# A change to a kernel

A Trainium2 kernel in Tile. Each change is traced through the code before it is run; then its result is given, and at the end why.

## The inputs

From the reference program:

~~~python
kernel_name = 'mk_conv_seq_d1_conv_nhwc128_f3ea0d'
~~~

The reference program's inputs, by name, type and shape:

~~~text
x: float32 [2, 256, 128, 128]
L0_conv_ln_t_w: float32 [128]
L0_conv_ln_t_b: float32 [128]
L0_conv_t_wi: float32 [384, 128]
L0_conv_t_bi: float32 [384]
L0_conv_t_wo: float32 [128, 128]
L0_conv_t_bo: float32 [128]
L0_conv_ln_f_w: float32 [128]
L0_conv_ln_f_b: float32 [128]
L0_conv_f_wi: float32 [384, 128]
L0_conv_f_bi: float32 [384]
L0_conv_f_wo: float32 [128, 128]
L0_conv_f_bo: float32 [128]
L0_conv_ln_n_w: float32 [128]
L0_conv_ln_n_b: float32 [128]
L0_conv_w1: float32 [512, 128]
L0_conv_b1: float32 [512]
L0_conv_w2: float32 [128, 512]
L0_conv_b2: float32 [128]
~~~

## The kernel

This version passes the check below. Parts that the changes do not touch are left out, as marked.

~~~python
import math
from contextlib import ExitStack
import concourse.bass as bass
import concourse.tile as tile
from concourse import mybir
from concourse.masks import make_identity
from concourse._compat import with_exitstack
F32 = mybir.dt.float32
BF16 = mybir.dt.bfloat16
I32 = mybir.dt.int32
AF = mybir.ActivationFunctionType
ALU = mybir.AluOpType
AX = mybir.AxisListType
PSUM = bass.MemoryType.PSUM
DRAM = bass.MemoryType.DRAM
P = 128
H = 4
D = 32
BAND = 16
EPS = 1e-5
NEG = -1e38
NT = 4
GA = 8
GB = 16
RUN = 32
SAFE = 30.0
LARGE = 1e20
EXP_SET = "natural_log_exp_and_others"
class Consts:
    pass
def load_constants(ctx, tc, x, t_wiT, t_woT, f_wiT, f_woT, w1T, w2T, cols, rows):
    nc = tc.nc
    B, T, FB, C = x.shape
    k = Consts()
    k.NI = w1T.shape[1] // P
    const = ctx.enter_context(tc.tile_pool(name="const", bufs=1))
    k.const = const
    k.cols = const.tile([P, 16], F32, name="cols_sb")
    nc.sync.dma_start(k.cols, cols)
    k.rows = const.tile([P, 3, C], F32, name="rows_sb")
    for i in range(3):
        nc.sync.dma_start(k.rows[:, i, :], rows[i : i + 1, :].partition_broadcast(P).squeeze(1))
    def weight(src, n, name):
        t = const.tile([P, n], F32, name=name)
        nc.scalar.dma_start(t, src)
        return t
    k.wiT = (weight(t_wiT, 3 * C, "t_wiT_sb"), weight(f_wiT, 3 * C, "f_wiT_sb"))
    k.woT = (weight(t_woT, C, "t_woT_sb"), weight(f_woT, C, "f_woT_sb"))
    k.w1T = weight(w1T, k.NI * P, "w1T_sb")
    k.w2T = const.tile([P, k.NI, C], F32, name="w2T_sb")
    nc.scalar.dma_start(k.w2T, w2T.rearrange("(j p) c -> p j c", p=P))
    k.ident = const.tile([P, P], F32, name="ident")
    make_identity(nc, k.ident)
    k.mhalf = const.tile([P, NT], F32, name="mhalf")
    nc.vector.memset(k.mhalf, -0.5)
    dram = ctx.enter_context(tc.tile_pool(name="dram", bufs=1, space=DRAM))
    k.x1 = [dram.tile([T, FB, C], F32, name=f"x1_{b}") for b in range(B)]
    return k
def shifted_path(tc, k, x, out):
    nc = tc.nc
    B, T, FB, C = x.shape
    NI = k.NI
    NC_T = T // P
    scale = 1.0 / math.sqrt(D)
    with ExitStack() as ctx:
        gconst = ctx.enter_context(tc.tile_pool(name="gconst", bufs=1))
        xpool = ctx.enter_context(tc.tile_pool(name="gx", bufs=3))
        work = ctx.enter_context(tc.tile_pool(name="gwork", bufs=3))
        small = ctx.enter_context(tc.tile_pool(name="gsmall", bufs=6))
        ps_s = ctx.enter_context(tc.tile_pool(name="gps_s", bufs=2, space=PSUM))
        ps = ctx.enter_context(tc.tile_pool(name="gps", bufs=4, space=PSUM))
        ident_b = gconst.tile([P, P], BF16, name="ident_b")
        nc.vector.tensor_copy(ident_b, k.ident)
        mask_t = gconst.tile([P, 3, P], BF16, name="mask_t")
        nc.gpsimd.memset(mask_t, 0.0)
# ... lines 76 to 80 left out
        mask_f = gconst.tile([P, NT, P], BF16, name="mask_f")
# ... lines 82 to 88 left out
        for i in (2, 7):
            t = gconst.tile([P, 1], F32, name=f"bqs{i}")
            nc.vector.tensor_scalar_mul(t, k.cols[:, i : i + 1], scale)
            bqs.append(t)
        def col(i):
            return k.cols[:, i : i + 1]
        def norm_transposed(src, w_col, b_col):
            stats = small.tile([P, NT, 6], F32, name="stats")
            mv = small.tile([P, NT, 2], F32, name="mv")
            for i in range(NT):
                nc.vector.bn_stats(stats[:, i, :], src(i))
                nc.vector.bn_aggr(mv[:, i, :], stats[:, i, :])
            rstd = small.tile([P, NT], F32, name="rstd")
            nc.gpsimd.tensor_scalar(rstd, mv[:, :, 1], EPS, None, ALU.add)
            nc.gpsimd.tensor_tensor(rstd, rstd, k.mhalf, ALU.pow)
            xh = work.tile([P, NT, C], F32, name="xh")
            xp = ps.tile([P, NT * P], F32, name="xp", tag="ps")
# ... lines 106 to 110 left out
            xnT = work.tile([P, NT * P], F32, name="xnT")
            nc.scalar.activation(xnT, xp, AF.Identity, bias=col(b_col), scale=col(w_col))
            return xnT
        def attention(src, dst, which, banks, mask, exp_after):
# ... lines 115 to 117 left out
            qp = ps.tile([P, NT * P], F32, name="qp", tag="ps")
            nc.tensor.matmul(qp, wi[:, 0:C], xnT, start=True, stop=True)
            qT = work.tile([P, NT * P], F32, name="qT")
            nc.scalar.activation(qT, qp, AF.Identity, bias=bqs[which], scale=scale)
            kp = ps.tile([P, NT * P], F32, name="kp", tag="ps")
            nc.tensor.matmul(kp, wi[:, C : 2 * C], xnT, start=True, stop=True)
            kT = work.tile([P, NT * P], F32, name="kT")
            nc.scalar.activation(kT, kp, AF.Identity, bias=col(c0 + 3), scale=1.0)
            vp = ps.tile([P, NT, C], F32, name="vp", tag="ps")
# ... lines 127 to 130 left out
            v = work.tile([P, NT, C], F32, name="v")
            nc.vector.tensor_copy(v, vp)
            pT = {}
            for bi, (rows_, _) in enumerate(banks):
                nb = sum(len(ks) for _, _, ks in rows_)
                nr = len(rows_)
                for hp in range(H // 2):
                    sp = ps_s.tile([P, 2, 512], F32, name="sp")
# ... lines 139 to 152 left out
                    nmax = small.tile([P, 2, nr], F32, name="nmax")
# ... lines 154 to 164 left out
                    p = work.tile([P, 2, nb * P], F32, name="p", tag="p")
                    rsum = small.tile([P, 2, nr], F32, name="rsum")
# ... lines 167 to 191 left out
                    for j in range(2):
                        tp = ps.tile([P, 512], F32, name="tp", tag="ps")
# ... lines 194 to 197 left out
                        t = work.tile([P, nb * P], F32, name="pT", tag="pT", bufs=6)
# ... lines 199 to 203 left out
            op = ps.tile([P, NT * P], F32, name="op", tag="ps")
# ... lines 205 to 214 left out
            oT = work.tile([P, NT * P], F32, name="oT")
            nc.scalar.activation(oT, op, AF.Identity, bias=col(c0 + 4), scale=1.0)
            yp = ps.tile([P, NT, C], F32, name="yp", tag="ps")
# ... lines 218 to 222 left out
        def order_act(ins, after):
            if after is not None:
                tc.add_manual_dep(
                    ins.ins, after.name,
                    mybir.DependencyInfo(mybir.DependencyClass.NoSync, mybir.DependencyReason.DATA),
                    reason="activation tables",
                )
# ... lines 230 to 234 left out
        for b in range(B):
            xv = x[b].rearrange("(o p) f c -> p o f c", p=P)
            x1v = k.x1[b].rearrange("(o p) f c -> p o f c", p=P)
            for f0 in range(0, FB, GA):
                xt = xpool.tile([P, GA, NC_T, C], F32, name="xt", tag="x")
                for o in range(NC_T):
                    nc.sync.dma_start(xt[:, :, o, :], xv[:, o, f0 : f0 + GA, :])
                for g in range(0, GA, seq_per):
                    cur = xt[:, g : g + seq_per].rearrange("p f o c -> p (f o) c")
                    rd = work.tile([P, NT, C], F32, name="rd")
# ... lines 245 to 254 left out
        for b in range(B):
            x1v = k.x1[b].rearrange("t f c -> f t c")
            outv = out[b].rearrange("t f c -> f t c")
            for t0 in range(0, T, GB):
                xt = xpool.tile([P, GB, C], F32, name="xb", tag="x")
                nc.sync.dma_start(xt, x1v[:, t0 : t0 + GB, :])
                x2 = xpool.tile([P, GB, C], F32, name="x2", tag="x2", bufs=2)
# ... lines 262 to 270 left out
                for g in range(0, GB, NT):
                    cur = x2[:, g : g + NT, :]
                    xnT = norm_transposed(lambda i: cur[:, i, :], 10, 11)
                    hT = work.tile([P, NI, NT * P], F32, name="hT", bufs=2)
                    for j in range(NI):
                        hp_ = ps.tile([P, NT * P], F32, name="hp", tag="ps")
# ... lines 277 to 280 left out
                    res = work.tile([P, NT, C], F32, name="res")
                    nc.gpsimd.tensor_tensor(
                        res, cur, k.rows[:, 2:3, :].to_broadcast([P, NT, C]), ALU.add
                    )
                    zp = ps.tile([P, NT, C], F32, name="zp", tag="ps")
                    for i in range(NT):
                        for j in range(NI):
                            nc.tensor.matmul(
                                zp[:, i], hT[:, j, i * P : (i + 1) * P], k.w2T[:, j, :],
                                start=(j == 0), stop=(j == NI - 1),
                            )
                    nc.vector.tensor_tensor(res, zp, res, ALU.add)
                    nc.sync.dma_start(outv[:, t0 + g : t0 + g + NT, :], res)
def fold(tc, k):
    nc = tc.nc
    const = k.const
    C = P
    scale = 1.0 / math.sqrt(D)
    def col(i):
        return k.cols[:, i : i + 1]
    k.ones = const.tile([P, P], F32, name="ones")
    nc.vector.memset(k.ones, 1.0)
    k.wf, k.wn, k.bq, k.orow = [], [], [], []
    tests = const.tile([P, 6], F32, name="tests")
    with tc.tile_pool(name="foldp", bufs=2) as fp, tc.tile_pool(name="foldps", bufs=1, space=PSUM) as pp:
        for a in range(2):
            c0 = 5 * a
            wi, wo = k.wiT[a], k.woT[a]
            bp = pp.tile([P, 2], F32, name="bp")
            nc.tensor.matmul(bp[:, 0:1], wi[:, 0:C], col(c0 + 1), start=True, stop=True)
            nc.tensor.matmul(bp[:, 1:2], wi[:, 2 * C : 3 * C], col(c0 + 1), start=True, stop=True)
            bq = const.tile([P, 1], F32, name=f"bq{a}")
            nc.vector.tensor_scalar(bq, bp[:, 0:1], col(c0 + 2), scale, ALU.add, ALU.mult)
            bv = fp.tile([P, 1], F32, name="bv")
            nc.vector.tensor_tensor(bv, bp[:, 1:2], col(c0 + 4), ALU.add)
            wf = const.tile([P, 3 * C], F32, name=f"wf{a}")
            nc.vector.tensor_scalar(wf[:, 0:C], wi[:, 0:C], col(c0), scale, ALU.mult, ALU.mult)
            nc.vector.tensor_scalar(wf[:, C : 3 * C], wi[:, C : 3 * C], col(c0), None, ALU.mult)
            wn = const.tile([P, C], F32, name=f"wn{a}")
            nc.vector.tensor_scalar(wn, wo, -1.0, None, ALU.mult)
            bvb = fp.tile([P, P], F32, name="bvb")
            nc.vector.tensor_scalar(bvb, k.ones, bv, None, ALU.mult)
            op = pp.tile([P, C], F32, name="op")
            nc.tensor.matmul(op, bvb, wo, start=True, stop=True)
            orow = const.tile([P, C], F32, name=f"orow{a}")
            nc.vector.tensor_tensor(orow, op, k.rows[:, a, :], ALU.add)
            brp = pp.tile([1, P], F32, name="brp")
            nc.tensor.matmul(brp, bq, k.ident, start=True, stop=True)
            br = fp.tile([1, P], F32, name="br")
            nc.vector.tensor_copy(br, brp)
            gq = pp.tile([P, P], F32, name="gq")
            nc.tensor.matmul(gq, wf[:, 0:C], wf[:, 0:C], start=True, stop=False)
            nc.tensor.matmul(gq, br, br, start=False, stop=True)
            gk = pp.tile([P, P], F32, name="gk")
            nc.tensor.matmul(gk, wf[:, C : 2 * C], wf[:, C : 2 * C], start=True, stop=True)
            gs = fp.tile([P, P], F32, name="gs")
            nc.vector.tensor_copy(gs, gq)
            nc.vector.tensor_tensor(gs, gk, gs, ALU.mult)
            for h in range(H):
                r = slice(h * D, (h + 1) * D)
                nc.vector.tensor_reduce(tests[r, 3 * a : 3 * a + 1], gs[r, r], AX.X, ALU.add)
            for j, w in ((1, wf[:, 2 * C : 3 * C]), (2, wo)):
                sq = fp.tile([P, P], F32, name="sq")
                nc.vector.tensor_tensor(sq, w, w, ALU.mult)
                nc.vector.tensor_reduce(tests[:, 3 * a + j : 3 * a + j + 1], sq, AX.X, ALU.add)
            k.wf.append(wf)
            k.wn.append(wn)
            k.bq.append(bq)
            k.orow.append(orow)
        b1p = pp.tile([P, k.NI], F32, name="b1p")
# ... lines 351 to 354 left out
        k.b1 = const.tile([P, k.NI], F32, name="b1")
        nc.vector.tensor_tensor(k.b1, b1p, k.cols[:, 12 : 12 + k.NI], ALU.add)
        k.w1f = const.tile([P, k.NI * P], F32, name="w1f")
        nc.vector.tensor_scalar(k.w1f, k.w1T, col(10), None, ALU.mult)
        tp = pp.tile([P, 6], F32, name="tp")
        nc.tensor.matmul(tp, k.ones, tests, start=True, stop=True)
        ok = fp.tile([P, 6], F32, name="ok")
        for a in range(2):
            nc.vector.tensor_scalar(
                ok[:, 3 * a : 3 * a + 1], tp[:, 3 * a : 3 * a + 1], SAFE * SAFE / (C * (C + 1)), None, ALU.is_le
            )
            nc.vector.tensor_scalar(
                ok[:, 3 * a + 1 : 3 * a + 3], tp[:, 3 * a + 1 : 3 * a + 3], LARGE, None, ALU.is_le
            )
        allok = fp.tile([P, 1], F32, name="allok")
        nc.vector.tensor_reduce(allok, ok, AX.X, ALU.min)
        flag = const.tile([P, 1], I32, name="flag")
        nc.vector.tensor_copy(flag, allok)
    return nc.values_load(flag[0:1, 0:1], min_val=0, max_val=1)
class Group:
    def __init__(self, path, src, dst, before=None, store=None):
        self.path, self.src, self.dst = path, src, dst
        self.before, self.store = before, store
    def load(self):
        if self.before is not None:
            self.before()
    def bias(self):
        pass
    def statistics(self):
        path, vector = self.path, self.path.vector
        self.mv = path.small.tile([P, NT, 2], F32, name="mv")
        stats = path.small.tile([P, NT, 6], F32, name="stats")
        for i in range(NT):
            vector.bn_stats(stats[:, i, :], self.src()[:, i, :])
        for i in range(NT):
            vector.bn_aggr(self.mv[:, i, :], stats[:, i, :])
    def root(self):
        path, gpsimd = self.path, self.path.gpsimd
        self.rstd = path.small.tile([P, NT], F32, name="rstd")
        gpsimd.tensor_scalar(self.rstd, self.mv[:, :, 1], EPS, None, ALU.add)
        gpsimd.tensor_tensor(self.rstd, self.rstd, path.k.mhalf, ALU.pow)
    def normalize(self):
        path, vector = self.path, self.path.vector
        self.xh = path.work.tile([P, NT, P], F32, name="xh", bufs=4)
        for i in range(NT):
            vector.tensor_scalar(
                self.xh[:, i, :], self.src()[:, i, :], self.mv[:, i, 0:1], self.rstd[:, i : i + 1],
                ALU.subtract, ALU.mult,
            )
    def transpose(self):
        path = self.path
        self.xp = path.bank([P, NT * P], "xp")
        for i in range(NT):
            path.tensor.transpose(self.xp[:, i * P : (i + 1) * P], self.xh[:, i, :], path.k.ident)
    def take_transposed(self):
        path = self.path
        self.xnT = path.work.tile([P, NT * P], F32, name="xnT")
        path.scalar.copy(self.xnT, self.xp)
    def first_half(self):
        pass
    def first_function(self):
        pass
    def first_mask(self):
        pass
    def second_half(self):
        pass
    def second_function(self):
        pass
    def second_mask(self):
        pass
    def last_sum(self):
        pass
    def queries_keys(self):
        pass
    def take_query(self):
        pass
    def take_key(self):
        pass
    def values(self):
        pass
    def take_values(self):
        pass
    def weigh(self):
        pass
    def invert(self):
        pass
    def divide(self):
        pass
    def output(self):
        pass
    def finish(self):
        pass
class Attention(Group):
    which = None
    def bias(self):
        self.dst_tile()
        self.path.gpsimd.tensor_tensor(
            self.dst(), self.src(), self.path.k.orow[self.which].unsqueeze(1).to_broadcast([P, NT, P]), ALU.add
        )
    def dst_tile(self):
        pass
    def queries_keys(self):
        path = self.path
        wf = path.k.wf[self.which]
        self.qp = path.bank([P, NT * P], "qp")
        path.tensor.matmul(self.qp, wf[:, 0:P], self.xnT, start=True, stop=True)
        self.kp = path.bank([P, NT * P], "kp")
        path.tensor.matmul(self.kp, wf[:, P : 2 * P], self.xnT, start=True, stop=True)
    def take_query(self):
        path = self.path
        self.qT = path.work.tile([P, NT * P], F32, name="qT")
        path.scalar.activation(self.qT, self.qp, AF.Identity, bias=path.k.bq[self.which], scale=1.0)
    def take_key(self):
        path = self.path
        self.kT = path.work.tile([P, NT * P], F32, name="kT")
        path.vector.tensor_copy(self.kT, self.kp)
    def values(self):
        path = self.path
        wv = path.k.wf[self.which][:, 2 * P : 3 * P]
        self.vp = path.bank([P, NT, P], "vp")
        for i in range(NT):
            path.tensor.matmul(self.vp[:, i], self.xnT[:, i * P : (i + 1) * P], wv, start=True, stop=True)
    def take_values(self):
        path = self.path
        self.v = path.work.tile([P, NT, P], F32, name="v")
        path.scalar.copy(self.v, self.vp)
    def invert(self):
        path = self.path
        ln = path.work.tile([P, NT * P], F32, name="ln", bufs=2)
        path.scalar.activation(ln, self.rp, AF.Ln)
        self.r0 = path.work.tile([P, NT * P], F32, name="r0", bufs=2)
        path.scalar.activation(self.r0, ln, AF.Exp, scale=-1.0)
    def divide(self):
        path, vector = self.path, self.path.vector
        t = path.work.tile([P, NT * P], F32, name="t", bufs=2)
        vector.tensor_tensor(t, self.rp, self.r0, ALU.mult)
        u = path.work.tile([P, NT * P], F32, name="u", bufs=2)
        vector.tensor_tensor(u, self.op, self.r0, ALU.mult)
        self.oT = path.work.tile([P, NT * P], F32, name="oT", bufs=2)
        vector.scalar_tensor_tensor(self.oT, t, 2.0, u, ALU.subtract, ALU.mult)
    def output(self):
        path = self.path
        self.yp = path.bank([P, NT, P], "yp")
        for i in range(NT):
            path.tensor.matmul(
                self.yp[:, i], self.oT[:, i * P : (i + 1) * P], path.k.wn[self.which], start=True, stop=True
            )
    def finish(self):
        self.path.vector.tensor_tensor(self.dst(), self.yp, self.dst(), ALU.add)
        if self.store is not None:
            self.store(self.dst())
def rows_of(h):
    return slice(h * D, (h + 1) * D)
class OverTime(Attention):
    which = 0
    W = 3 * P
    def dst_tile(self):
        rd = self.path.work.tile([P, NT, P], F32, name="rd", bufs=5)
        self.dst = lambda: rd
    def scores(self, s):
        path = self.path
        W, a = self.W, 2 * s * P
        self.sp = [path.bank([P, W], "sp") for h in range(H)]
        for h in range(H):
            r = rows_of(h)
            path.tensor.matmul(
                self.sp[h][:, 0 : 2 * P], self.kT[r, a : a + P], self.qT[r, a : a + 2 * P], start=True, stop=True
            )
        for h in range(H):
            r = rows_of(h)
            path.tensor.matmul(
                self.sp[h][:, 2 * P : W], self.kT[r, a + P : a + 2 * P], self.qT[r, a + P : a + 2 * P],
                start=True, stop=True,
            )
    def weights(self, s):
        path = self.path
        for h in range(H):
            path.scalar.activation(self.p[:, s, h, 0 : self.W], self.sp[h], AF.Exp)
    def mask(self, s):
        path = self.path
        for n in (2, 0):
            blk = self.block(s, n)
            path.gpsimd.affine_select(
                out=blk, in_=blk, compare_op=ALU.is_ge, fill=path.zero, base=0,
                pattern=[[0, H], [1, P]], channel_multiplier=-1,
            )
    def block(self, s, n):
        return self.p[:, s, :, n * P : (n + 1) * P]
    def add(self, engine, s):
        engine.tensor_tensor(self.block(s, 3), self.block(s, 1), self.block(s, 2), ALU.add)
    def first_half(self):
        self.p = self.path.work.tile([P, 2, H, self.W + P], F32, name="pt", tag="p", bufs=2)
        self.scores(0)
    def first_function(self):
        self.weights(0)
    def first_mask(self):
        self.mask(0)
        self.add(self.path.gpsimd, 0)
    def second_half(self):
        self.scores(1)
    def second_function(self):
        self.weights(1)
    def second_mask(self):
        self.mask(1)
    def last_sum(self):
        self.add(self.path.vector, 1)
    def weigh(self):
        path = self.path
        p, v, W = self.p, self.v, self.W
        rp = path.bank([P, 2, 2 * P], "rp")
        sums = p.rearrange("p s h (n q) -> p s h n q", q=P)[:, :, :, 0:4:3, :]
        for h in range(H):
            path.tensor.matmul(rp[rows_of(h), :, :], path.k.ones[:, 0:D], sums[:, :, h], start=True, stop=True)
        op = path.bank([P, 2, 2 * P], "op")
        for s in range(2):
            for h in range(H):
                r = rows_of(h)
                path.tensor.matmul(op[r, s, :], v[:, 2 * s, r], p[:, s, h, 0 : 2 * P], start=True, stop=False)
            for h in range(H):
                r = rows_of(h)
                path.tensor.matmul(
                    op[r, s, P : 2 * P], v[:, 2 * s + 1, r], p[:, s, h, 2 * P : W], start=False, stop=True
                )
        self.op = op.rearrange("p s q -> p (s q)")
        self.rp = rp.rearrange("p s q -> p (s q)")
class OverBands(Attention):
    which = 1
    by_vector = 1
    def scores(self, heads):
        path = self.path
        self.sp = {h: path.bank([P, NT * P], "sp") for h in heads}
        for i in range(NT):
            c = slice(i * P, (i + 1) * P)
            for h in heads:
                r = rows_of(h)
                path.tensor.matmul(self.sp[h][:, c], self.kT[r, c], self.qT[r, c], start=True, stop=True)
    def first_function(self):
        for h in range(H):
            self.path.scalar.activation(self.p[:, h].rearrange("p i q -> p (i q)"), self.sp[h], AF.Exp)
    def first_mask(self):
        path = self.path
        for h in range(H - self.by_vector):
            blk = self.p[:, h]
            for s in (1, -1):
                path.gpsimd.affine_select(
                    out=blk, in_=blk, compare_op=ALU.is_ge, fill=path.zero, base=BAND,
                    pattern=[[0, NT], [-s, P]], channel_multiplier=s,
                )
    def second_mask(self):
        path = self.path
        for h in range(H - self.by_vector, H):
            blk = self.p[:, h]
            path.vector.tensor_tensor(blk, blk, path.band.unsqueeze(1).to_broadcast([P, NT, P]), ALU.mult)
    def take_key(self):
        path = self.path
        self.kT = path.work.tile([P, NT * P], F32, name="kT")
        path.scalar.copy(self.kT, self.kp)
    def first_half(self):
        self.p = self.path.work.tile([P, H, NT, P], F32, name="pf", tag="p", bufs=2)
        self.scores(range(H))
    def weigh(self):
        path = self.path
        self.rp = path.bank([P, NT * P], "rp")
        for h in range(H):
            path.tensor.matmul(
                self.rp[rows_of(h), :], path.k.ones[:, 0:D], self.p[:, h].rearrange("p i q -> p (i q)"),
                start=True, stop=True,
            )
        self.op = path.bank([P, NT * P], "op")
        for i in range(NT):
            c = slice(i * P, (i + 1) * P)
            for h in range(H):
                r = rows_of(h)
                path.tensor.matmul(self.op[r, c], self.v[:, i, r], self.p[:, h, i, :], start=True, stop=True)
class FeedForward(Group):
    def bias(self):
        path = self.path
        self.res = path.work.tile([P, NT, P], F32, name="res")
        path.gpsimd.tensor_tensor(
            self.res, self.src(), path.k.rows[:, 2:3, :].to_broadcast([P, NT, P]), ALU.add
        )
    def hidden(self, js):
        path = self.path
        for j in js:
            self.hp[j] = path.bank([P, NT * P], "hp")
            path.tensor.matmul(self.hp[j], path.k.w1f[:, j * P : (j + 1) * P], self.xnT, start=True, stop=True)
    def gelus(self, js):
        path = self.path
        for j in js:
            path.scalar.activation(self.hT[:, j, :], self.hp[j], AF.Gelu, bias=path.k.b1[:, j : j + 1], scale=1.0)
    def first_half(self):
        self.hp = {}
        self.hT = self.path.work.tile([P, self.path.k.NI, NT * P], F32, name="hT")
        self.hidden((0, 1))
    def first_function(self):
        self.gelus((0, 1))
    def second_half(self):
        self.hidden((2, 3))
    def second_function(self):
        self.gelus((2, 3))
    def weigh(self):
        path, NI = self.path, self.path.k.NI
        self.zp = path.bank([P, NT, P], "zp")
        for i in range(NT):
            for j in range(NI):
                path.tensor.matmul(
                    self.zp[:, i], self.hT[:, j, i * P : (i + 1) * P], path.k.w2T[:, j, :],
                    start=(j == 0), stop=(j == NI - 1),
                )
    def divide(self):
        self.path.vector.tensor_tensor(self.res, self.zp, self.res, ALU.add)
        self.store(self.res)
class InOrder:
    def __init__(self, tc, engine):
        self.tc, self.engine = tc, engine
    def __getattr__(self, name):
        emit = getattr(self.engine, name)
        def pinned(*args, **kwargs):
            return self.tc.keep_in_program_order(emit(*args, **kwargs))
        return pinned
class BoundedPath:
    def __init__(self, ctx, tc, k):
        self.tc, self.nc, self.k = tc, tc.nc, k
        self.xpool = ctx.enter_context(tc.tile_pool(name="xpool", bufs=3))
        self.work = ctx.enter_context(tc.tile_pool(name="work", bufs=3))
        self.small = ctx.enter_context(tc.tile_pool(name="small", bufs=6))
        self.ps = ctx.enter_context(tc.tile_pool(name="ps", bufs=8, space=PSUM))
        self.tensor, self.vector = InOrder(tc, tc.nc.tensor), InOrder(tc, tc.nc.vector)
        self.scalar, self.gpsimd = InOrder(tc, tc.nc.scalar), InOrder(tc, tc.nc.gpsimd)
        self.zero = 0.0
        once = ctx.enter_context(tc.tile_pool(name="once", bufs=1))
        self.band = once.tile([P, P], F32, name="band")
        tc.nc.gpsimd.memset(self.band, 1.0)
        for s in (1, -1):
            tc.nc.gpsimd.affine_select(
                out=self.band, in_=self.band, compare_op=ALU.is_ge, fill=0.0, base=BAND,
                pattern=[[-s, P]], channel_multiplier=s,
            )
    def bank(self, shape, name):
        return self.ps.tile(shape, F32, name=name, tag="ps")
    def groups(self, x, out):
        nc, k = self.nc, self.k
        B, T, FB, C = x.shape
        NC_T = T // P
        S = NT // NC_T
        for b in range(B):
            xv = x[b].rearrange("(o p) f c -> p o f c", p=P)
            x1v = k.x1[b].rearrange("(o p) f c -> p o f c", p=P)
            for f0 in range(0, FB, GA):
                held = {}
                def load(f0=f0, xv=xv, held=held):
                    held["x"] = self.xpool.tile([P, GA, NC_T, C], F32, name="xt", tag="x")
                    for o in range(NC_T):
                        nc.sync.dma_start(held["x"][:, :, o, :], xv[:, o, f0 : f0 + GA, :])
                for g in range(0, GA, S):
                    def src(g=g, held=held):
                        return held["x"][:, g : g + S].rearrange("p f o c -> p (f o) c")
                    def store(t, f=f0 + g, x1v=x1v):
                        for o in range(NC_T):
                            nc.sync.dma_start(
                                x1v[:, o, f : f + S, :],
                                t.rearrange("p (f o) c -> p f o c", o=NC_T)[:, :, o, :],
                            )
                    yield OverTime(self, src, None, load if g == 0 else None, store)
        for b in range(B):
            x1v = k.x1[b].rearrange("t f c -> f t c")
            outv = out[b].rearrange("t f c -> f t c")
            for r0 in range(0, T, RUN):
                run = []
                for t0 in range(r0, r0 + RUN, GB):
                    held = {}
                    def load(t0=t0, x1v=x1v, held=held):
                        held["x"] = self.xpool.tile([P, GB, C], F32, name="xb", tag="x")
                        nc.sync.dma_start(held["x"], x1v[:, t0 : t0 + GB, :])
                        held["x2"] = self.xpool.tile([P, GB, C], F32, name="x2", tag="x2", bufs=2 * RUN // GB)
                    def part(name, g, held=held):
                        return lambda: held[name][:, g : g + NT, :]
                    def store(t, g, outv=outv):
                        nc.sync.dma_start(outv[:, g : g + NT, :], t)
                    run += [(t0 + g, part("x", g), part("x2", g), None if g else load, store) for g in range(0, GB, NT)]
                for i, (_, x_, x2, load, _) in enumerate(run):
                    g = OverBands(self, x_, x2, load)
                    if i == len(run) - 1:
                        g.by_vector = 2
                    yield g
                for g, _, x2, _, store in run:
                    yield FeedForward(self, x2, None, None, lambda t, g=g, store=store: store(t, g))
    def run(self, x, out):
        groups = list(self.groups(x, out))
        def do(n, *names):
            if 0 <= n < len(groups):
                for name in names:
                    getattr(groups[n], name)()
        def at(n, kind):
            return 0 <= n < len(groups) and isinstance(groups[n], kind)
        self.scalar.preload_act_table_set(EXP_SET)
        for n in range(-10, len(groups) + 2):
            feeds = [at(n - 2 + i, FeedForward) for i in range(5)]
            bands = [at(n - 2 + i, OverBands) for i in range(5)]
            do(n + 10, "load")
            do(n + 3, "statistics")
            if bands[2] and feeds[1]:
                self.scalar.preload_act_table_set(EXP_SET)
            do(n, "first_half", "first_function", "first_mask")
            do(n + 2, "normalize")
            do(n + 3, "root")
            if bands[2]:
                do(n, "second_mask")
            if feeds[2] and feeds[3]:
                do(n + 1, "transpose", "take_transposed")
            do(n - 1, "weigh")
            if not feeds[1]:
                do(n - 1, "invert")
            if bands[2]:
                do(n - 2, "output", "finish")
            do(n - 1, "divide")
            if feeds[3] and not feeds[2]:
                do(n + 1, "transpose", "take_transposed")
            do(n, "second_half", "second_function")
            if not bands[2]:
                do(n, "second_mask", "bias")
                if at(n + RUN // NT, OverBands):
                    do(n + RUN // NT, "bias")
                do(n - 2, "output", "finish")
            do(n + 1, "queries_keys", "take_query", "take_key", "values", "take_values")
            do(n, "last_sum")
            if at(n + 2, Attention):
                do(n + 2, "transpose", "take_transposed")
def bounded_path(tc, k, x, out):
    with ExitStack() as ctx:
        BoundedPath(ctx, tc, k).run(x, out)
@with_exitstack
def conv_seq_kernel(
    ctx: ExitStack,
    tc: tile.TileContext,
    x: bass.AP,
# ... lines 791 to 796 left out
    cols: bass.AP,
    rows: bass.AP,
    out: bass.AP,
):
    k = load_constants(ctx, tc, x, t_wiT, t_woT, f_wiT, f_woT, w1T, w2T, cols, rows)
    bounded = fold(tc, k)
    with tc.If(bounded > 0) as cmp:
# ... lines 804 to 806 left out
def kernel(**inputs):
    import numpy as np
    import concourse.bacc as bacc
    from concourse.bass_utils import run_bass_kernel_spmd
    a = {k.removeprefix("L0_conv_"): np.asarray(v) for k, v in inputs.items()}
    C = a["x"].shape[-1]
    columns = []
    for k in ("t", "f"):
        columns += [a[f"ln_{k}_w"], a[f"ln_{k}_b"], *a[f"{k}_bi"].reshape(3, C)]
    columns += [a["ln_n_w"], a["ln_n_b"], *a["b1"].reshape(-1, C)]
    arrays = {
        "x": a["x"],
# ... lines 819 to 824 left out
        "cols": np.stack(columns, axis=1),
        "rows": np.stack([a["t_bo"], a["f_bo"], a["b2"]]),
    }
    arrays = {f"in_{k}": np.ascontiguousarray(v) for k, v in arrays.items()}
    nc = bacc.Bacc("TRN2", target_bir_lowering=False, num_devices=1)
    args = [
        nc.dram_tensor(k, v.shape, mybir.dt.from_np(v.dtype), kind="ExternalInput").ap()
        for k, v in arrays.items()
    ]
    args.append(nc.dram_tensor("out", a["x"].shape, F32, kind="ExternalOutput").ap())
    with tile.TileContext(nc, schedule_with_timeline_sim=True) as tc:
        conv_seq_kernel(tc, *args)
    r = run_bass_kernel_spmd(nc, [arrays], core_ids=[0])
    return r.results[0]["out"]
~~~

## The check

Each version is built for the chip and then run in the instruction-level simulator with its race detector on. The run must end, and the outputs must be finite and agree with the reference within bounds. A version can fail by a data race, a semaphore race, a deadlock, NaN or inf, wrong values, a read of memory that it has not written, or a refusal by the build. The simulator fills memory that was never written with NaN and refuses most reads of bytes that still belong to an earlier tile. Tile gives a tile its slot at its first write; tiles of one tag take their slots in the order in which the code first writes them, while other ready work may be reordered; a deadlock over slots is found when the kernel is built.

## Change 1, to the kernel above

~~~diff
--- before.py
+++ after.py
@@ -1,5 +1,6 @@
 import math
 from contextlib import ExitStack
+from functools import partial
 import concourse.bass as bass
 import concourse.tile as tile
 from concourse import mybir
@@ -371,6 +372,10 @@
         flag = const.tile([P, 1], I32, name="flag")
         nc.vector.tensor_copy(flag, allok)
     return nc.values_load(flag[0:1, 0:1], min_val=0, max_val=1)
+def by_rows(t):
+    return t.rearrange("p (t i q) -> p i t q", i=NT, q=D)
+def by_tile(t):
+    return t.rearrange("p (i t q) -> p i t q", i=NT, q=D)
 class Group:
     def __init__(self, path, src, dst, before=None, store=None):
         self.path, self.src, self.dst = path, src, dst
@@ -395,21 +400,25 @@
         gpsimd.tensor_tensor(self.rstd, self.rstd, path.k.mhalf, ALU.pow)
     def normalize(self):
         path, vector = self.path, self.path.vector
-        self.xh = path.work.tile([P, NT, P], F32, name="xh", bufs=4)
+        self.xh = path.work.tile([P, NT, P], F32, name="xh", bufs=2)
         for i in range(NT):
             vector.tensor_scalar(
                 self.xh[:, i, :], self.src()[:, i, :], self.mv[:, i, 0:1], self.rstd[:, i : i + 1],
                 ALU.subtract, ALU.mult,
             )
-    def transpose(self):
-        path = self.path
-        self.xp = path.bank([P, NT * P], "xp")
+    def turn(self):
+        path = self.path
+        z = path.work.tile([P, H, P], F32, name="z", bufs=2)
+        path.vector.transpose(
+            z.rearrange("p c (t q) -> p c t q", q=D), self.xh.rearrange("p t (c q) -> p c t q", q=D)
+        )
+        self.turned = path.dram.tile([H, D, NT, P], F32, name="turned")
         for i in range(NT):
-            path.tensor.transpose(self.xp[:, i * P : (i + 1) * P], self.xh[:, i, :], path.k.ident)
-    def take_transposed(self):
+            path.nc.sync.dma_start(self.turned[:, :, i, :].rearrange("c a x -> a c x"), z[rows_of(i)])
+    def fetch(self):
         path = self.path
         self.xnT = path.work.tile([P, NT * P], F32, name="xnT")
-        path.scalar.copy(self.xnT, self.xp)
+        path.nc.sync.dma_start(self.xnT, self.turned.rearrange("c a i x -> (c a) (i x)"))
     def first_half(self):
         pass
     def first_function(self):
@@ -447,12 +456,9 @@
 class Attention(Group):
     which = None
     def bias(self):
-        self.dst_tile()
         self.path.gpsimd.tensor_tensor(
             self.dst(), self.src(), self.path.k.orow[self.which].unsqueeze(1).to_broadcast([P, NT, P]), ALU.add
         )
-    def dst_tile(self):
-        pass
     def queries_keys(self):
         path = self.path
         wf = path.k.wf[self.which]
@@ -467,7 +473,7 @@
     def take_key(self):
         path = self.path
         self.kT = path.work.tile([P, NT * P], F32, name="kT")
-        path.vector.tensor_copy(self.kT, self.kp)
+        path.scalar.copy(self.kT, self.kp)
     def values(self):
         path = self.path
         wv = path.k.wf[self.which][:, 2 * P : 3 * P]
@@ -487,9 +493,9 @@
     def divide(self):
         path, vector = self.path, self.path.vector
         t = path.work.tile([P, NT * P], F32, name="t", bufs=2)
-        vector.tensor_tensor(t, self.rp, self.r0, ALU.mult)
+        vector.tensor_tensor(by_rows(t), by_tile(self.rp), by_tile(self.r0), ALU.mult)
         u = path.work.tile([P, NT * P], F32, name="u", bufs=2)
-        vector.tensor_tensor(u, self.op, self.r0, ALU.mult)
+        vector.tensor_tensor(by_rows(u), by_tile(self.op), by_tile(self.r0), ALU.mult)
         self.oT = path.work.tile([P, NT * P], F32, name="oT", bufs=2)
         vector.scalar_tensor_tensor(self.oT, t, 2.0, u, ALU.subtract, ALU.mult)
     def output(self):
@@ -502,15 +508,12 @@
     def finish(self):
         self.path.vector.tensor_tensor(self.dst(), self.yp, self.dst(), ALU.add)
         if self.store is not None:
-            self.store(self.dst())
+            self.store()
 def rows_of(h):
     return slice(h * D, (h + 1) * D)
 class OverTime(Attention):
     which = 0
     W = 3 * P
-    def dst_tile(self):
-        rd = self.path.work.tile([P, NT, P], F32, name="rd", bufs=5)
-        self.dst = lambda: rd
     def scores(self, s):
         path = self.path
         W, a = self.W, 2 * s * P
@@ -605,10 +608,6 @@
         for h in range(H - self.by_vector, H):
             blk = self.p[:, h]
             path.vector.tensor_tensor(blk, blk, path.band.unsqueeze(1).to_broadcast([P, NT, P]), ALU.mult)
-    def take_key(self):
-        path = self.path
-        self.kT = path.work.tile([P, NT * P], F32, name="kT")
-        path.scalar.copy(self.kT, self.kp)
     def first_half(self):
         self.p = self.path.work.tile([P, H, NT, P], F32, name="pf", tag="p", bufs=2)
         self.scores(range(H))
@@ -629,9 +628,8 @@
 class FeedForward(Group):
     def bias(self):
         path = self.path
-        self.res = path.work.tile([P, NT, P], F32, name="res")
         path.gpsimd.tensor_tensor(
-            self.res, self.src(), path.k.rows[:, 2:3, :].to_broadcast([P, NT, P]), ALU.add
+            self.dst(), self.src(), path.k.rows[:, 2:3, :].to_broadcast([P, NT, P]), ALU.add
         )
     def hidden(self, js):
         path = self.path
@@ -641,7 +639,10 @@
     def gelus(self, js):
         path = self.path
         for j in js:
-            path.scalar.activation(self.hT[:, j, :], self.hp[j], AF.Gelu, bias=path.k.b1[:, j : j + 1], scale=1.0)
+            path.scalar.activation(
+                by_rows(self.hT[:, j, :]), by_tile(self.hp[j]), AF.Gelu,
+                bias=path.k.b1[:, j : j + 1], scale=1.0,
+            )
     def first_half(self):
         self.hp = {}
         self.hT = self.path.work.tile([P, self.path.k.NI, NT * P], F32, name="hT")
@@ -662,8 +663,8 @@
                     start=(j == 0), stop=(j == NI - 1),
                 )
     def divide(self):
-        self.path.vector.tensor_tensor(self.res, self.zp, self.res, ALU.add)
-        self.store(self.res)
+        self.path.vector.tensor_tensor(self.dst(), self.zp, self.dst(), ALU.add)
+        self.store()
 class InOrder:
     def __init__(self, tc, engine):
         self.tc, self.engine = tc, engine
@@ -681,6 +682,7 @@
         self.ps = ctx.enter_context(tc.tile_pool(name="ps", bufs=8, space=PSUM))
         self.tensor, self.vector = InOrder(tc, tc.nc.tensor), InOrder(tc, tc.nc.vector)
         self.scalar, self.gpsimd = InOrder(tc, tc.nc.scalar), InOrder(tc, tc.nc.gpsimd)
+        self.dram = ctx.enter_context(tc.tile_pool(name="turns", bufs=3, space=DRAM))
         self.zero = 0.0
         once = ctx.enter_context(tc.tile_pool(name="once", bufs=1))
         self.band = once.tile([P, P], F32, name="band")
@@ -692,53 +694,69 @@
             )
     def bank(self, shape, name):
         return self.ps.tile(shape, F32, name=name, tag="ps")
+    @staticmethod
+    def of_times(ap, i, f):
+        o = ap.shape[0] // P
+        return ap.rearrange("(o t q) f c -> o q t f c", o=o, q=D)[i % o][:, :, f]
+    @staticmethod
+    def of_bands(ap, a, n):
+        return ap[a : a + n].rearrange("t (m q) c -> q (t m) c", q=D)
+    def quad(self, held, name, bufs):
+        held[name] = self.xpool.tile([P, NT, NT, P], F32, name=name, tag=name, bufs=bufs)
     def groups(self, x, out):
         nc, k = self.nc, self.k
         B, T, FB, C = x.shape
         NC_T = T // P
-        S = NT // NC_T
         for b in range(B):
-            xv = x[b].rearrange("(o p) f c -> p o f c", p=P)
-            x1v = k.x1[b].rearrange("(o p) f c -> p o f c", p=P)
             for f0 in range(0, FB, GA):
                 held = {}
-                def load(f0=f0, xv=xv, held=held):
-                    held["x"] = self.xpool.tile([P, GA, NC_T, C], F32, name="xt", tag="x")
-                    for o in range(NC_T):
-                        nc.sync.dma_start(held["x"][:, :, o, :], xv[:, o, f0 : f0 + GA, :])
-                for g in range(0, GA, S):
-                    def src(g=g, held=held):
-                        return held["x"][:, g : g + S].rearrange("p f o c -> p (f o) c")
-                    def store(t, f=f0 + g, x1v=x1v):
-                        for o in range(NC_T):
-                            nc.sync.dma_start(
-                                x1v[:, o, f : f + S, :],
-                                t.rearrange("p (f o) c -> p f o c", o=NC_T)[:, :, o, :],
-                            )
-                    yield OverTime(self, src, None, load if g == 0 else None, store)
+                def load(i, f0=f0, b=b, held=held):
+                    if i == 0:
+                        self.quad(held, "x", 3)
+                    f = f0 + i // NC_T * NT
+                    nc.sync.dma_start(held["x"][rows_of(i)], self.of_times(x[b], i, slice(f, f + NT)))
+                def store(g, f0=f0, b=b, held=held):
+                    for i in range(NT if g % 2 else 0):
+                        f = f0 + i // NC_T * NT + g
+                        nc.sync.dma_start(
+                            self.of_times(k.x1[b], i, slice(f - 1, f + 1)), held["res"][rows_of(i), :, g - 1 : g + 1]
+                        )
+                def part(name, g, held=held):
+                    if name == "res" and name not in held:
+                        self.quad(held, "res", 2)
+                    return held[name][:, :, g]
+                for g in range(NT):
+                    yield OverTime(self, partial(part, "x", g), partial(part, "res", g), partial(load, g), partial(store, g))
         for b in range(B):
-            x1v = k.x1[b].rearrange("t f c -> f t c")
-            outv = out[b].rearrange("t f c -> f t c")
             for r0 in range(0, T, RUN):
                 run = []
                 for t0 in range(r0, r0 + RUN, GB):
                     held = {}
-                    def load(t0=t0, x1v=x1v, held=held):
-                        held["x"] = self.xpool.tile([P, GB, C], F32, name="xb", tag="x")
-                        nc.sync.dma_start(held["x"], x1v[:, t0 : t0 + GB, :])
-                        held["x2"] = self.xpool.tile([P, GB, C], F32, name="x2", tag="x2", bufs=2 * RUN // GB)
+                    def load(i, t0=t0, b=b, held=held):
+                        if i == 0:
+                            self.quad(held, "x", 3)
+                            self.quad(held, "x2", 2 * RUN // GB)
+                        nc.sync.dma_start(
+                            held["x"][rows_of(i)].rearrange("q g t c -> q (g t) c"), self.of_bands(k.x1[b], t0 + NT * i, NT)
+                        )
+                    def store(g, t0=t0, b=b, held=held):
+                        for i in range(NT if g % 2 else 0):
+                            nc.sync.dma_start(
+                                self.of_bands(out[b], t0 + NT * i + g - 1, 2),
+                                held["res"][rows_of(i), g - 1 : g + 1].rearrange("q g t c -> q (g t) c"),
+                            )
                     def part(name, g, held=held):
-                        return lambda: held[name][:, g : g + NT, :]
-                    def store(t, g, outv=outv):
-                        nc.sync.dma_start(outv[:, g : g + NT, :], t)
-                    run += [(t0 + g, part("x", g), part("x2", g), None if g else load, store) for g in range(0, GB, NT)]
-                for i, (_, x_, x2, load, _) in enumerate(run):
-                    g = OverBands(self, x_, x2, load)
+                        if name == "res" and name not in held:
+                            self.quad(held, "res", 2)
+                        return held[name][:, g]
+                    run += [(g, part, load, store) for g in range(NT)]
+                for i, (g, part, load, _) in enumerate(run):
+                    group = OverBands(self, partial(part, "x", g), partial(part, "x2", g), partial(load, g))
                     if i == len(run) - 1:
-                        g.by_vector = 2
-                    yield g
-                for g, _, x2, _, store in run:
-                    yield FeedForward(self, x2, None, None, lambda t, g=g, store=store: store(t, g))
+                        group.by_vector = 2
+                    yield group
+                for g, part, _, store in run:
+                    yield FeedForward(self, partial(part, "x2", g), partial(part, "res", g), None, partial(store, g))
     def run(self, x, out):
         groups = list(self.groups(x, out))
         def do(n, *names):
@@ -752,34 +770,31 @@
             feeds = [at(n - 2 + i, FeedForward) for i in range(5)]
             bands = [at(n - 2 + i, OverBands) for i in range(5)]
             do(n + 10, "load")
-            do(n + 3, "statistics")
+            do(n + 4, "statistics")
             if bands[2] and feeds[1]:
                 self.scalar.preload_act_table_set(EXP_SET)
             do(n, "first_half", "first_function", "first_mask")
-            do(n + 2, "normalize")
-            do(n + 3, "root")
+            do(n + 2, "fetch")
+            do(n + 3, "normalize", "turn")
+            do(n + 4, "root")
             if bands[2]:
                 do(n, "second_mask")
-            if feeds[2] and feeds[3]:
-                do(n + 1, "transpose", "take_transposed")
             do(n - 1, "weigh")
             if not feeds[1]:
                 do(n - 1, "invert")
             if bands[2]:
                 do(n - 2, "output", "finish")
             do(n - 1, "divide")
-            if feeds[3] and not feeds[2]:
-                do(n + 1, "transpose", "take_transposed")
             do(n, "second_half", "second_function")
             if not bands[2]:
                 do(n, "second_mask", "bias")
                 if at(n + RUN // NT, OverBands):
                     do(n + RUN // NT, "bias")
+            do(n + 1, "queries_keys", "take_query", "take_key")
+            if not bands[2]:
                 do(n - 2, "output", "finish")
-            do(n + 1, "queries_keys", "take_query", "take_key", "values", "take_values")
+            do(n + 1, "values", "take_values")
             do(n, "last_sum")
-            if at(n + 2, Attention):
-                do(n + 2, "transpose", "take_transposed")
 def bounded_path(tc, k, x, out):
     with ExitStack() as ctx:
         BoundedPath(ctx, tc, k).run(x, out)
~~~

### Trace

1. The diff in order:
   - It adds an import of `partial` and the helpers `by_rows` and `by_tile`.
   - `xh` goes from 4 buffers to 2.
   - `transpose` and `take_transposed` give way to `turn` (tile `z`, DRAM tile `turned`, 4 DMAs) and `fetch` (one DMA into `xnT`).
   - `dst_tile` and tile `rd` go; `take_key` moves to the scalar engine for every class.
   - `divide` and `gelus` write permuted views; `finish` and `FeedForward.divide` write `self.dst()` and call `store()` without an argument.
   - The `turns` pool is in DRAM, with `bufs=3`. `quad` makes tiles `x`, `x2` and `res` of [128, 4, 4, 128].
   - `load` now takes `i` and fills only `rows_of(i)`; `store` runs on odd `g`.
   - In `run`, statistics and root move to n+4, normalize and turn to n+3, fetch to n+2, and `finish` moves past `take_key`.

2. Space per partition. A quad is 4*4*128*4 = 8192 bytes. `x` had 3 buffers of 8192 and still does; `x2` stays at 4 of 8192. Added: `res` 2*8192 = 16384 and `z` 2*2048 = 4096. Removed: `rd` 5*2048 = 10240, the old `res` 3*2048 = 6144, and two `xh` buffers, 4096. The net is 20480 - 20480 = 0, so SBUF does not grow. PSUM loses its `xp` use and keeps 8 banks.

3. Does the turn give the right matrix? With blockwise 32x32 transposes, which the Trainium skill states for the Vector engine, `z[(i,a), c, (t,q)] = xh[(i,q), t, (c,a)]`. Both views are [128, 4, 4, 32]. The DMA writes `turned[c, a, i, x]` from `z[rows_of(i)]`, [32, 4, 128] on both sides. `fetch` gives channel (c a) on partitions and column (i t q). Four DMAs cover i = 0..3, so all of `turned` is written before `fetch`. Tile orders the DRAM read after those writes. Group m turns at n = m-3 and fetches at n = m-2. This closes.

4. Are tokens in the right order for attention? For OverTime, `of_times` gives partition q of row block i the time o*128 + t*32 + q, with o = i % NC_T and f = f0 + i//NC_T*4 + g. Column (i t q) is therefore time order inside tile i, and with NC_T = 2, as `scores(s)` uses it, tiles 0,1 form one sequence and 2,3 the next. For bands, `of_bands` gives row block i the time t0 + 4i + g and frequency (m q), which is column (t q) of tile i. Both match the masks.

5. Does the way back match? `by_rows(t)` writes column (t i q) from PSUM column (i t q). `output` then slices 128 columns for tile t, giving partitions (i q) and `yp[:, t]`. `dst()` is [128, t, c] in both phases. `hT[:, j, :]` gets the same permutation before `weigh`. Each vector `tensor_tensor` in `Attention.divide` has one PSUM input and one from SBUF, `r0`. Indices close.

6. `res` slots. An OverTime quad starting at m0 is created at the bias of n = m0. The last `finish` of its group m0+3 runs at n = m0+5, and the quad two later starts at n = m0+8, so two buffers suffice. Stores run at g = 1 and g = 3 over g-1..g, after both finishes, covering g = 0..3. Closed.

7. Can the first phase read an incomplete `x`? Loads are `partial(load, g)`, and `do(n + 10, "load")` runs one group per trip. For quad 0: n = -10 loads rows 0-31, n = -9 rows 32-63, n = -8 rows 64-95, n = -7 rows 96-127. The first reader is statistics of group 0, at n+4 = 0, so n = -4. All 128 partitions are written by then. For OverTime, bias of group m comes at n = m. For a middle quad, groups 4..7, loads run at n = -6..-3 and first statistics at n = 0. That phase closes.

8. Does the band phase have an earlier reader? It does: `if at(n + RUN // NT, OverBands): do(n + RUN // NT, "bias")`, with RUN // NT = 32 // 4 = 8. Let m0 be the first OverBands index. At n = m0-8, group n is not OverBands, so the branch is taken and bias of m0 is emitted. It reads `self.src()`, that is `held["x"][:, 0]`, over all 128 partitions.

9. What has been loaded by then? Loads so far are group m0 at n = m0-10 (i = 0, rows 0-31), m0+1 at n = m0-9 (rows 32-63), and m0+2 at n = m0-8, at the top of the same trip (rows 64-95). Group m0+3, i = 3, loads `rows_of(3)` at n = m0-7, one trip later. Before the change, one `load` at g == 0 filled the whole tile at n = m0-10, two trips before the bias. The lead of 10 against 8 is too short for a tile that now takes four trips.

10. Could Tile's ordering rescue it? Dependencies follow program order. The i = 3 DMA comes after the gpsimd read, so Tile records a write after a read and holds the DMA behind the bias. The bias thus never sees those rows. Partitions 96-127 of this `x` tile are unwritten under this owner. The slot, one of three in tag `x`, last held an OverTime quad or was never used. Group m0+1 has its bias at n = m0-7, after the i = 3 load, so only g = 0 of the quad is hit. The second quad, starting at m0+4, repeats it: bias at n = m0-4, last load at n = m0-3. Later runs repeat it in the FeedForward trips.

11. Could something else stop the kernel earlier? The load of quad q at n = 4q-10 needs the slot of quad q-3, whose last bias is at n = 4q-9. That DMA is not pinned by `InOrder`, so it can be scheduled later, and the former code had the same distances. `fetch` and `turn` DMAs are also unpinned, so no cycle appears. The Trainium skill gives the DVE transpose in 32x32 blocks from SBUF to SBUF; it does not say how a multi-dimensional fp32 view is accepted, which leaves some chance of a refusal at build.

12. Weighing. The turn, permutation, `res` lifetime and space all close. The fault met on every schedule is the early bias of the first group in each band quad, reading partitions 96-127 of `x` before the `i = 3` load. Its result would also be wrong values or NaN, but the read itself is what the simulator should refuse first. A build refusal over the transpose view is only possible. The forecast is an illegal read of unwritten or foreign bytes.

Verdict before the run: it reads memory that it has not written, or goes out of bounds (chance of passing: 4 in 100).

### Result

The version read memory that it had not written, or went out of bounds.

~~~text
RuntimeError: Attempt to read data for sbuf tensor x_14880 (id: 1894) accessed memory that's potentially conflicting with
  - x_13398 (line 705, id: 1708)
~~~

## Trying a fix

Steps 8 to 10 found it: x_14880 is likely the first band quad, whose early bias reads rows 96-127 before their load; x_13398 (line 705) is likely the slot's earlier quad. The repair must move the fourth load ahead of that bias, and start the loop accordingly.

~~~diff
--- before.py
+++ after.py
@@ -767,8 +767,8 @@
             return 0 <= n < len(groups) and isinstance(groups[n], kind)
         self.scalar.preload_act_table_set(EXP_SET)
-        for n in range(-10, len(groups) + 2):
+        for n in range(-11, len(groups) + 2):
             feeds = [at(n - 2 + i, FeedForward) for i in range(5)]
             bands = [at(n - 2 + i, OverBands) for i in range(5)]
-            do(n + 10, "load")
+            do(n + 11, "load")
             do(n + 4, "statistics")
             if bands[2] and feeds[1]:
~~~

The fourth load now stands at the top of trip m0-8, ahead of the bias in that trip; the second quad closes likewise at m0-4. Starting at -11 still loads group 0. No buffer is added. A load at 4q-11 waits for the bias at 4q-9, a longer wait but no cycle, because nothing before that bias needs the new quad. A fault in the feed-forward stores, which the first one may have hidden, remains the larger risk. Chance of passing: 84 in 100.

The patched version passed the check.

The pass confirms that issuing the fourth load in the same trip as the early bias, ahead of it, removes the read; the patched version was not run on a chip. It is a cure and keeps the whole change. Where an OverTime quad held the slot last, in the first phase and the first band run, a quad's first load now stands two trips, not one, ahead of the bias that frees it; the count of 4q-11 against 4q-9 holds only there, since in later band runs the slot's last reader comes before the load. The first phase, which did not need it, moves too. Loading the whole band quad at `i == 0` would also put every row ahead of the bias; that was not run. The `range(-11, ...)` edit was not tested alone. The feared feed-forward store fault did not show.

## Why change 1 failed

The deciding rule, no read of bytes that still belong to an earlier tile, is the checker's; the order comes from the code, which Tile follows when it holds a later write behind an earlier read. The earlier kernel was protected by one DMA of the whole tile, issued for its first group two trips before the bias. A chip would be harmed too (not run): the bias would put stale bytes into `x2`, the residual that the output is built from.

The trace in hindsight. The forecast was right, and by the right cause: steps 8 to 10 decided it, and their counts hold, as does the space sum of step 2. Step 4 takes NC_T = 2, which `scores(s)` requires. Step 11's doubt that the build might refuse the four-dimensional fp32 `transpose` is settled: the program was built and simulated, and the patched version keeps `turn`. The trace claimed no second fault, and the passing run showed none.

To carry over. When one load of a whole tile is split over several pipeline trips, find the earliest reader in every phase, prefetched calls such as the bias eight groups ahead included, and check that every part a reader takes is issued before that reader.
